# A change to a kernel

A Trainium2 kernel in raw Bass. Each change is traced through the code before it is run; then its result is given, and at the end why.

## The inputs

From the reference program:

~~~python
kernel_name = 'mk_gnn_ffn_d1_gnn_r8_d09e81'
~~~

The reference program's inputs, by name, type and shape:

~~~text
x: float32 [384, 1024]
src: int32 [6144]
dst: int32 [6144]
edge_type_5: int32 [6144]
L0_gnn_edge_type_weights: float32 [4]
L0_gnn_wq: float32 [1024, 1024]
L0_gnn_bq: float32 [1024]
L0_gnn_wk: float32 [1024, 1024]
L0_gnn_bk: float32 [1024]
L0_gnn_wv: float32 [1024, 1024]
L0_gnn_bv: float32 [1024]
L0_gnn_wiq: float32 [1024, 1024]
L0_gnn_biq: float32 [1024]
L0_gnn_wik: float32 [1024, 1024]
L0_gnn_bik: float32 [1024]
L0_gnn_wiv: float32 [1024, 1024]
L0_gnn_biv: float32 [1024]
L0_gnn_wo: float32 [1024, 1024]
L0_gnn_bo: float32 [1024]
L0_ffn_ln_g: float32 [1024]
L0_ffn_ln_b: float32 [1024]
L0_ffn_router_w: float32 [1024, 8]
L0_ffn_eg: float32 [8, 1024]
L0_ffn_eb: float32 [8, 1024]
L0_ffn_W1: float32 [8, 1024, 512]
L0_ffn_b1: float32 [8, 512]
L0_ffn_W2: float32 [8, 1024, 512]
L0_ffn_b2: float32 [8, 512]
L0_ffn_Wo: float32 [8, 512, 1024]
L0_ffn_bo: float32 [8, 1024]
~~~

## The kernel

This version passes the check below. Parts that the changes do not touch are left out, as marked.

~~~python
from contextlib import ExitStack, contextmanager
import numpy as np
import concourse.bass as bass
from concourse import mybir
from concourse.alu_op_type import AluOpType as ALU
F32 = mybir.dt.float32
F32R = mybir.dt.float32r
F16 = mybir.dt.float16
I32 = mybir.dt.int32
U32 = mybir.dt.uint32
ACT = mybir.ActivationFunctionType
AX = mybir.AxisListType.X
P = 128
N = 384
NT = N // P
D = 1024
KT = D // P
HEADS = 16
HD = D // HEADS
EDGES = 6144
EG = EDGES // P
NE = 8
HF = 512
HT = HF // P
EPS = 1e-5
NEG = -1e30
BIG = 3.0e38
CK = 4
CW = 512
CE = CK * CW
GNN_CHUNKS = 7 * 4
EXP_CHUNKS = 6
# ... lines 33 to 38 stand in the diff
        if e < NE:
            order += [(e, 0), (e, 1), (e, 2), (e, 3)]
        if e > 0:
            order += [(e - 1, 4), (e - 1, 5)]
    return order
EXPERT_ORDER = expert_order()
CHUNKS = GNN_CHUNKS + len(EXPERT_ORDER)
RAWS = 7
OUT_LAST = GNN_CHUNKS - 1
# ... lines 48 to 50 left out
SLOT = [c % 3 for c in range(OUT_LAST)] + [4] + [(3, 0, 1, 2, 4)[j % 5] for j in range(len(EXPERT_ORDER))]
RAW = [c % 3 if c < OUT_LAST else (c - OUT_LAST) % 5 if c < LNB_FREE else (5, 6, 3, 4, 0, 1, 2)[(c - LNB_FREE) % RAWS] for c in range(CHUNKS)]
FIRST = GNN_CHUNKS + 5
LAST = (NE - 2, NE - 1)
# ... lines 55 to 60 left out
def gnn_ffn(nc, x, src, dst, ety, srcb, dstb, ew, wg, bcols, bo, lng, lnb, lnbc_in, rw, egc, ebc, wf, b1, b2, be, out):
    ctx = ExitStack()
    with ctx:
        def sem(name):
            return ctx.enter_context(nc.semaphore(name))
        def psum(name, shape, dt=F32):
            return ctx.enter_context(nc.psum_tensor(name, shape, dt))
        def sb(stack, name, shape, dt):
            return stack.enter_context(nc.sbuf_tensor(name, shape, dt))
        raw = sb(ctx, "raw", [P, 3, CE], F32)
        hi = [sb(ctx, f"hi{s}", [P, CE], F32R) for s in range(3)]
        lo = [sb(ctx, f"lo{s}", [P, CE], F32R) for s in range(3)]
        ident = sb(ctx, "ident", [P, P], F32)
        small = sb(ctx, "small", [P, 70], F32)
        gbias = sb(ctx, "gbias", [P, 6, KT], F32)
        gnn = ExitStack()
        with gnn:
# ... lines 78 to 85 stand in the diff
            k_lo = sb(gnn, "k_lo", [P, KT, N], F32R)
# ... lines 87 to 93 stand in the diff
                wterm = sb(early, "wterm", [P, 4, EG], F32)
                dump = sb(early, "dump", [P, EG], F32)
                later = sb(early, "later", [P, WIN * P], F32)
                cols = sb(early, "cols", [P, 3, EG], I32)
                colf = sb(early, "colf", [P, 6, EG], F32)
                bits = sb(early, "bits", [P, 2, EG], I32)
# ... lines 100 to 108 stand in the diff
            with ExitStack() as over:
                over_wo_hi = sb(over, "over_wo_hi", [P, CE], F32R)
            raw3 = sb(ffn, "raw3", [P, CE], F32)
            with ExitStack() as last:
                yg = sb(last, "yg", [P, 2 * NT, D], F32)
            xg = sb(ffn, "xg", [P, 2, D], F32)
            xg_hi = sb(ffn, "xg_hi", [P, 2, KT, P], F32R)
            xg_lo = sb(ffn, "xg_lo", [P, 2, KT, P], F32R)
            xres = sb(ffn, "xres", [P, NT, D], F32)
            raw5 = sb(ffn, "raw5", [P, CE], F32)
            lngb, lnbb = raw5[:, 0:D], raw5[:, D:2 * D]
            x2sg = sb(ffn, "x2sg", [P, 2 * CW], F32)
            x2c, sg, bob = x2sg[:, 0:CW], x2sg[:, CW:2 * CW], x2sg[:, 0:D]
            with ExitStack() as over2:
                over_wo_lo = sb(over2, "over_wo_lo", [P, CE], F32R)
            raw4 = sb(ffn, "raw4", [P, CE], F32)
            raws = [raw[:, j, :] for j in range(3)] + [raw3[:, :], raw4[:, :]]
            brow_f = raws[4]
            hi += [sb(ffn, "hi4", [P, CE], F32R), over_wo_hi]
            lo += [sb(ffn, "lo4", [P, CE], F32R), over_wo_lo]
            with ExitStack() as experts:
                y = sb(experts, "y", [P, 2, D], F32)
            xfb = sb(ffn, "xfb", [P, NT + 1, D], F32)
            xf, u = xfb[:, 0:NT, :], xfb[:, NT, :]
            brow = sb(ffn, "brow", [P, 2 * D], F32R)
            with ExitStack() as router:
                xft = sb(router, "xft", [P, KT, P], F32)
            raws += [raw5[:, :], xfb[:, NT - 1:NT + 1, :].rearrange("p a d -> p (a d)")]
            hh = sb(ffn, "hh", [P, CW], F32)
            with ExitStack() as router2:
                slot_oh = sb(router2, "slot_oh", [P, NE, NT, P], F16)
            ht_hi = sb(ffn, "ht_hi", [P, 2, HT, P], F32R)
            ht_lo = sb(ffn, "ht_lo", [P, 2, HT, P], F32R)
            rws = sb(ffn, "rws", [P, KT, NE], F32)
            egb = sb(ffn, "egb", [P, 2, NE, KT], F32)
            selx = sb(ffn, "selx", [P, 3, P], F32R)
            r8 = sb(ffn, "r8", [P, 12, NT, NE], F32)
            r3 = sb(ffn, "r3", [P, 10, NT], F32)
            sels = sb(ffn, "sels", [P, NE], F32)
            sel16 = sb(ffn, "sel16", [P, NT, NE], F16)
            ones16 = sb(ffn, "ones16", [P, P], F16)
            later16 = sb(ffn, "later16", [P, P], F16)
            slots16 = sb(ffn, "slots16", [P, P], F16)
            tok16 = sb(ffn, "tok16", [P, NT], F16)
# ... lines 153 to 163 left out
        mask_rows = mbuf[0:N * N, :].rearrange("(t p j) o -> p t (j o)", t=NT, p=P)
        ps = psum("ps", [P, 8, CW])
        B = [ps[:, i, :] for i in range(8)]
        raw_ready = [sem(f"raw_ready{s}") for s in range(RAWS)]
# ... lines 168 to 174 stand in the diff
        bank_hi, group_evacuated = sem("bank_hi"), sem("group_evacuated")
        types_ready, base_filled, base_ready, base_stored = sem("types_ready"), sem("base_filled"), sem("base_ready"), sem("base_stored")
# ... lines 177 to 183 stand in the diff
        stored = sem("stored")
        ffn_in, rows_in, ffn_consts, rows_ready = sem("ffn_in"), sem("rows_in"), sem("ffn_consts"), sem("rows_ready")
        resid_ready, var_ready, fr_ready, z_ready = sem("resid_ready"), sem("var_ready"), sem("fr_ready"), sem("z_ready")
        xf_turned, xft_ready, logits_ready, z_stored = sem("xf_turned"), sem("xft_ready"), sem("logits_ready"), sem("z_stored")
        gap_ready, gates_ready, sel_ready, pos_ready = sem("gap_ready"), sem("gates_ready"), sem("sel_ready"), sem("pos_ready")
        slot_oh_ready, tok_summed, tok_ready, rows_u_ready = sem("slot_oh_ready"), sem("tok_summed"), sem("tok_ready"), sem("rows_u_ready")
        u_ready, bw_ready, dve_scaled = sem("u_ready"), sem("bw_ready"), sem("dve_scaled")
        gathered, sel_set = [sem("gathered0"), sem("gathered1")], sem("sel_set")
        xg_turned, xg_scaled, xg_hi_done, xg_lo_done = sem("xg_turned"), sem("xg_scaled"), sem("xg_hi_done"), sem("xg_lo_done")
        x2_clipped, silu_done, h_ready, h_turned, ht_hi_done, ht_lo_done = (
            sem("x2_clipped"), sem("silu_done"), sem("h_ready"), sem("h_turned"), sem("ht_hi_done"), sem("ht_lo_done"))
        y_ready, y_stored = sem("y_ready"), [sem("y_stored0"), sem("y_stored1")]
        y_rows_in = [[sem(f"y_rows_in{j}_{t}") for t in range(NT)] for j in range(2)]
        last_oh, last_oh_turned, last_oh_ready = sem("last_oh"), sem("last_oh_turned"), sem("last_oh_ready")
        slot_gates, y_half, y_hi_done, y_lo_done = sem("slot_gates"), sem("y_half"), sem("y_hi_done"), sem("y_lo_done")
        rows_scaled, tile_added, last_summed, out_ready = sem("rows_scaled"), sem("tile_added"), sem("last_summed"), sem("out_ready")
        most_ready, over_raw, over_cols_in = sem("most_ready"), [sem(f"over_raw{s}") for s in range(3)], sem("over_cols_in")
        over_w_hi, over_w_lo, over_expert, over_z_in = sem("over_w_hi"), sem("over_w_lo"), sem("over_expert"), sem("over_z_in")
        over_sel, over_turned, over_hi, over_lo = sem("over_sel"), sem("over_turned"), sem("over_hi"), sem("over_lo")
        over_up, over_clipped, over_silu, over_h = sem("over_up"), sem("over_clipped"), sem("over_silu"), sem("over_h")
        over_scaled, over_h_turned, over_h_hi, over_h_lo, over_down, over_added = (
            sem("over_scaled"), sem("over_h_turned"), sem("over_h_hi"), sem("over_h_lo"), sem("over_down"), sem("over_added"))
        over_dve = sem("over_dve")
        def f0(e):
            return GNN_CHUNKS + 6 * e - 2
        def up_chunks(e):
            return f0(e) + (2 if e == 0 else 0)
        stat = small[:, 0:36].rearrange("p (t k) -> p t k", t=NT)
# ... lines 212 to 220 stand in the diff
        GATHERS = [(0, 0), (0, 1), (1, 0), (1, 1), (2, 0), (2, 1)]
        YG_SLOT = [0, 2, 4, 1, 3, 5]
        last_rows = raws[RAW[UP_LAST]][:, 0:2 * NT * P].rearrange("p (e t s) -> p e t s", e=2, t=NT)
        last_slots = hi[SLOT[UP_LAST]][:, D:D + 2 * NT * P].rearrange("p (e t s) -> p e t s", e=2, t=NT)
        y_hi = [hi[SLOT[c]][:, 0:D] for c in (UP_LAST, UP_LAST + 1)]
        y_lo = [lo[SLOT[c]][:, 0:D] for c in (UP_LAST, UP_LAST + 1)]
        slot_gate = r3[:, 7, 0:2]
        lg, eq, ranked, oh1, gates, oh2, pos, tmp, posm, over_gate = (r8[:, j, :, :] for j in range(10))
# ... lines 229 to 238 stand in the diff
            return B[4 * half + t]
        def f32(ap):
            return ap.bitcast(F32)
# ... lines 242 to 244 left out
        def crowded(engine, at_end=None):
# ... lines 246 to 254 left out
        def _(sp):
# ... lines 256 to 258 left out
            def load(c):
                if raw_before(c) is not None:
# ... lines 261 to 267 stand in the diff
                    sp.dma_start(mask_rows, mask8[:, :, :]).then_inc(base_stored, 16)
            sp.wait_ge(score_ready, NT * HEADS)
# ... lines 270 to 274 left out
            for a, b in ((rws[:, :, :], rw), (lnbc, lnbc_in), (egb[:, 0, :, :], egc), (egb[:, 1, :, :], ebc)):
                sp.dma_start(a, b).then_inc(ffn_in, 16)
# ... lines 277 to 283 stand in the diff
            for t in range(NT):
                sp.wait_ge(z_ready, t + 1)
# ... lines 286 to 291 left out
            def y_store(e, par):
                sp.wait_ge(y_ready, e + 1)
                sp.dma_start(ybuf[e * CAP:(e + 1) * CAP, :], y[:, par, :]).then_inc(y_stored[par], 16)
# ... lines 295 to 315 left out
            for n in range(2 * NT):
                rows, cut = slice(n % NT * P, (n % NT + 1) * P), slice(n // NT * CW, (n // NT + 1) * CW)
# ... lines 318 to 321 left out
        def _(pool):
# ... lines 323 to 329 left out
            pool.affine_select(out=ident[:, :], in_=ident[:, :], compare_op=ALU.not_equal, fill=1.0, base=0,
                               pattern=[[-1, P]], channel_multiplier=1).then_inc(consts_ready, 1)
            link(pool.memset(later[:, :], 1.0))
            pool.affine_select(out=later[:, :], in_=later[:, :], compare_op=ALU.is_gt, fill=0.0, base=0,
                               pattern=[[1, WIN * P]], channel_multiplier=-1).then_inc(consts_ready, 1)
# ... lines 335 to 341 left out
            for t in range(NT):
                pool.affine_select(out=mask8[:, t, t * P:(t + 1) * P], in_=mask8[:, t, t * P:(t + 1) * P], compare_op=ALU.not_equal,
                                   fill=0.0, base=0, pattern=[[-1, P]], channel_multiplier=1).then_inc(base_filled, 1)
            pool.wait_ge(base_stored, 16)
            for g in range(EG):
                pool.wait_ge(places_ready, g // PIECE + 1)
                if g and g % WIN == 0:
                    pool.wait_ge(scattered, 16 * g)
                pool.indirect_dma_start(out=mbuf[:, :], out_offset=bass.IndirectOffsetOnAxis(ap=bits[:, 1, g:g + 1], axis=0),
# ... lines 351 to 356 stand in the diff
                                        pattern=[[-1, NE]], channel_multiplier=1))
            pool.memset(ones16[:, :], 1.0).then_inc(ffn_consts, 1)
            link(pool.memset(later16[:, :], 1.0))
            pool.affine_select(out=later16[:, :], in_=later16[:, :], compare_op=ALU.is_gt, fill=0.0, base=0,
                               pattern=[[1, P]], channel_multiplier=-1).then_inc(ffn_consts, 1)
            pool.iota(slots16[:, :], pattern=[[1, P]], base=0, channel_multiplier=0,
                      allow_small_or_imprecise_dtypes=True).then_inc(ffn_consts, 1)
            pool.iota(tok16[:, :], pattern=[[P, NT]], base=0, channel_multiplier=1,
                      allow_small_or_imprecise_dtypes=True).then_inc(ffn_consts, 1)
            pool.iota(r8[:, 10, :, :], pattern=[[0, NT], [-1, NE]], base=NE, channel_multiplier=0,
# ... lines 367 to 383 stand in the diff
            for t in range(NT):
                pool.wait_ge(var_ready, 2 * t + 1)
# ... lines 386 to 432 left out
        def _(act):
# ... lines 434 to 442 left out
            def split_hi(c):
                act.wait_ge(raw_ready[RAW[c]], 16 * raw_loads(c))
                if before(c):
                    act.wait_ge(chunk_used, before(c))
                act.activation(hi[SLOT[c]][:, :], raws[RAW[c]], ACT.Copy).then_inc(hi_done, 1)
# ... lines 448 to 453 left out
            for half, t in X_HALVES:
                act.wait_ge(x_turned, 2 * t + half + 1)
                act.activation(xt_hi[:, CK * half:CK * (half + 1), t * P:(t + 1) * P],
                               x_bank(t, half).rearrange("p (k n) -> p k n", k=CK), ACT.Copy).then_inc(x_hi, 1)
            split_hi(1)
# ... lines 459 to 486 stand in the diff
                    link(act.activation(ewb[:, 1, :], ewb[:, 1, :], ACT.Exp, scale=-1.0))
                    act.activation(ewb[:, 1, :], ewb[:, 1, :], ACT.Ln, bias=1.0).then_inc(types_ready, 1)
# ... lines 489 to 508 stand in the diff
                if t:
                    act.wait_ge(logits_ready, t)
                for a in range(2):
                    act.wait_ge(xf_turned, 2 * t + a + 1)
                    act.activation(xft[:, 4 * a:4 * a + 4, :].rearrange("p k n -> p (k n)"), B[6 + a], ACT.Copy).then_inc(xft_ready, 1)
                if t == NT - 1:
                    split_hi(32)
                act.wait_ge(fr_ready, 2 * t + 2)
                act.activation(xf[:, t, :], xf[:, t, :], ACT.Identity, scale=fr[:, t, 6:7], bias=fr[:, t, 5:6]).then_inc(z_ready, 1)
# ... lines 518 to 521 left out
            act.activation(r3[:, 9, :], r3[:, 7, :], ACT.Sigmoid, scale=-1.0).then_inc(gates_ready, 1)
# ... lines 523 to 570 left out
            for half in range(2):
                act.wait_ge(y_half, half + 1)
                act.wait_ge(chunk_used, UP_LAST + 2)
                act.activation(y_hi[1][:, half * CW:(half + 1) * CW], y[:, 1, half * CW:(half + 1) * CW], ACT.Copy,
                               scale=slot_gate[:, 1:2]).then_inc(y_hi_done, 1)
            with crowded(act) as e:
# ... lines 577 to 581 left out
                for t in range(1, NT):
                    step = e * (NT - 1) + t
# ... lines 584 to 595 left out
        def _(dve):
# ... lines 597 to 601 left out
            def split_lo(c):
                dve.wait_ge(hi_done, c + 1)
                dve.tensor_tensor(lo[SLOT[c]][:, :], raws[RAW[c]], f32(hi[SLOT[c]][:, :]), ALU.subtract).then_inc(lo_done, 1)
# ... lines 605 to 612 left out
            def x_rest(n):
                half, t = X_HALVES[n]
                dve.wait_ge(x_hi, n + 1)
                cut = (slice(None), slice(CK * half, CK * (half + 1)), slice(t * P, (t + 1) * P))
# ... lines 617 to 628 left out
            def evac(i):
                m, h = HALVES[i]
                group = i
                n0 = sum(NT if NAMES[HALVES[j][0]] == "v2" else 4 for j in range(i))
# ... lines 633 to 641 stand in the diff
                for b in range(4):
                    o = 4 * h + b
                    dve.wait_ge(bank_hi, n0 + b + 1)
                    ins = dve.scalar_tensor_tensor(out=tl[:, o, :], in0=banks(group)[b][:, 0:N], scalar=gbias[:, m, o:o + 1],
                                                   in1=f32(th[:, o, :]), op0=ALU.add, op1=ALU.subtract)
                ins.then_inc(group_evacuated, 1)
            def edge_columns():
# ... lines 649 to 652 left out
                dve.wait_ge(consts_ready, 4)
# ... lines 654 to 670 left out
            def duplicates(q):
# ... lines 672 to 676 left out
                for j in range(PIECE):
                    g = q * PIECE + j
                    width = (WIN - g % WIN) * P
                    ins = dve.scalar_tensor_tensor(out=eqt[:, j % 2, 0:width], in0=keyb[:, j * P:j * P + width],
                                                   scalar=colf[:, 2, g:g + 1], in1=later[:, 0:width], op0=ALU.is_equal,
                                                   op1=ALU.mult, accum_out=colf[:, 3, g:g + 1])
                    link(ins)
                part = slice(q * PIECE, (q + 1) * PIECE)
# ... lines 685 to 739 stand in the diff
                for h in range(2):
                    ins = dve.bn_stats(stat[:, h, :], src[:, h * CW:(h + 1) * CW])
                link(ins)
                link(dve.bn_aggr(to, stat.rearrange("p a b -> p (a b)")))
            def centre(t, h):
                cut = slice(h * CW, (h + 1) * CW)
                dve.scalar_tensor_tensor(out=u[:, cut], in0=xres[:, t, cut], scalar=fmv[:, t, 0:1], in1=lngb[:, cut],
                                         op0=ALU.subtract, op1=ALU.mult).then_inc(u_ready, 1)
# ... lines 748 to 750 left out
            for t in range(NT):
                dve.wait_ge(resid_ready, t + 1)
                for h in range(2):
                    cut = slice(h * CW, (h + 1) * CW)
# ... lines 755 to 776 left out
                dve.tensor_scalar(fr[:, t, 1:2], fmv[:, t, 3:4], EPS, None, ALU.add).then_inc(var_ready, 1)
                if t == 0:
                    dve.wait_ge(ffn_in, 16 * 10)
                    link(dve.tensor_copy(brow[:, :], brow_f[:, :]))
                    dve.tensor_tensor(brow[32:48, :], brow_f[32:48, :], f32(brow[32:48, :]), ALU.subtract).then_inc(rows_ready, 1)
                elif t == 1:
                    split_lo(GNN_CHUNKS + 1)
            order, first_row = r8[:, 10, :, :], r8[:, 11, :, :]
            m1, m2, mx = r3[:, 0, :], r3[:, 1, :], r3[:, 2, :]
            def wide(v):
                return v.unsqueeze(2).to_broadcast([P, NT, NE])
            def largest(values, top, onehot):
                link(dve.tensor_reduce(top, values, AX, ALU.max))
                link(dve.tensor_tensor(eq, values, wide(top), ALU.is_equal))
# ... lines 791 to 794 left out
            dve.wait_ge(logits_ready, NT)
# ... lines 796 to 799 left out
            dve.tensor_tensor(sel16[:, :, :], oh1, oh2, ALU.add).then_inc(sel_ready, 1)
# ... lines 801 to 817 left out
            early = (slice(None), slice(None), slice(0, LAST[0]))
# ... lines 819 to 931 left out
            with crowded(dve) as e:
# ... lines 933 to 938 left out
                for t in range(1, NT):
                    step = e * (NT - 1) + t
# ... lines 941 to 960 left out
        def _(pe):
            def three(o, a, b, first, last):
                for n, (s, m) in enumerate(((0, 0), (0, 1), (1, 0))):
                    ins = pe.matmul(o, a[s], b[m], start=first and n == 0, stop=last and n == 2)
                return ins
# ... lines 966 to 975 left out
            def weight(c, k, cut=slice(0, CW)):
                w = slice(k * CW + cut.start, k * CW + cut.stop)
                return hi[SLOT[c]][:, w], lo[SLOT[c]][:, w]
            def half(i, parts=(0, 1)):
                m, h = HALVES[i]
                group = i
                if group >= 2:
                    pe.wait_ge(group_evacuated, group - 1)
                for part in parts:
                    c = 2 * i + part
                    wait_lo(pe, c)
                    if i == 0:
                        pe.wait_ge(x_lo, NT * (part + 1))
# ... lines 989 to 999 stand in the diff
                                            k == 0, k == KT - 1)
                        else:
                            for b in range(4):
# ... lines 1003 to 1048 stand in the diff
                for k in range(KT):
                    if k % 4 == 0:
                        pe.wait_ge(u_ready, 2 * t + k // 4 + 1)
# ... lines 1052 to 1056 left out
                    if t == NT - 1 and k == 0:
                        ins.then_inc(chunk_used, 1)
# ... lines 1059 to 1061 left out
                ins.then_inc(logits_ready, 1)
            for t in range(NT):
                tok = slice(t * P, (t + 1) * P)
                for h in range(2):
                    for k in range(KT):
# ... lines 1067 to 1073 stand in the diff
                                    k == 0, k == KT - 1)
                        if t == NT - 1 and (h, k) in ((0, CK), (1, 0), (1, CK - 1)):
                            ins.then_inc(chunk_used, 1)
# ... lines 1077 to 1182 left out
            with crowded(pe) as e:
                pe.wait_ge(over_sel, e + 1)
                pe.wait_ge(over_w_lo, e * EXP_CHUNKS + EXP_CHUNKS)
                for t in range(1, NT):
                    step = e * (NT - 1) + t
# ... lines 1188 to 1238 left out
~~~

## The check

Each version is built for the chip and then run in the instruction-level simulator with its race detector on. The run must end, and the outputs must be finite and agree with the reference within bounds. A version can fail by a data race, a semaphore race, a deadlock, NaN or inf, wrong values, a read of memory that it has not written, or a refusal by the build. The simulator fills memory that was never written with NaN and refuses most reads of bytes that still belong to an earlier tile.

## Change 1, to the kernel above

~~~diff
--- before.py
+++ after.py
@@ -33,6 +33,10 @@
 CAP = P
 WIN = 4
 PIECE = 12
+PAIRS = HEADS // 2
+STEPS = PAIRS * NT
+PR = 4
+ATS = 5
 def expert_order():
     order = []
     for e in range(NE + 1):
@@ -78,8 +82,9 @@
             with ExitStack() as before_v:
                 xt_hi = sb(before_v, "xt_hi", [P, KT, N], F32R)
                 xt_lo = sb(before_v, "xt_lo", [P, KT, N], F32R)
-            v_hi = sb(gnn, "v_hi", [P, NT, D], F32R)
-            v_lo = sb(gnn, "v_lo", [P, NT, D], F32R)
+                src_i = sb(before_v, "src_i", [P, 2, PIECE * P], I32)
+            v_hi = sb(gnn, "v_hi", [P, NT, PAIRS, 3 * HD], F32R)
+            v_lo = sb(gnn, "v_lo", [P, NT, PAIRS, 3 * HD], F32R)
             t_hi = sb(gnn, "t_hi", [P, KT, N], F32R)
             t_lo = sb(gnn, "t_lo", [P, KT, N], F32R)
             k_hi = sb(gnn, "k_hi", [P, KT, N], F32R)
@@ -87,7 +92,6 @@
             mask8 = sb(gnn, "mask8", [P, NT, N], F32)
             with ExitStack() as early:
                 xin = sb(early, "xin", [P, NT, D], F32)
-                src_i = sb(early, "src_i", [P, 2, PIECE * P], I32)
                 dst_i = sb(early, "dst_i", [P, 2, PIECE * P], I32)
                 keyb = sb(early, "keyb", [P, PIECE * P], F32)
                 eqt = sb(early, "eqt", [P, 2, WIN * P], F32)
@@ -100,9 +104,8 @@
                 ewb = sb(early, "ewb", [P, 4, 4], F32)
             q_hi = sb(gnn, "q_hi", [P, KT, N], F32R)
             q_lo = sb(gnn, "q_lo", [P, KT, N], F32R)
-            pr = sb(gnn, "pr", [P, 3, NT, N], F32)
-            at_hi = sb(gnn, "at_hi", [P, 2, NT, N], F32R)
-            at_lo = sb(gnn, "at_lo", [P, 2, NT, N], F32R)
+            pr = sb(gnn, "pr", [P, PR, NT, N], F32)
+            at_hi, at_lo = (s[SLOT[OUT_LAST - 1]][:, 0:ATS * N].rearrange("p (a n) -> p a n", a=ATS) for s in (hi, lo))
         with ExitStack() as ffn:
             hi.append(sb(ffn, "hi3", [P, CE], F32R))
             lo.append(sb(ffn, "lo3", [P, CE], F32R))
@@ -168,7 +171,7 @@
         hi_done, lo_done, chunk_used = sem("hi_done"), sem("lo_done"), sem("chunk_used")
         x_in = [sem(f"x_in{t}") for t in range(NT)]
         edges_in, bias_in, keys_in = sem("edges_in"), sem("bias_in"), [sem("keys_in0"), sem("keys_in1")]
-        consts_ready = sem("consts_ready")
+        consts_ready, zeros_ready = sem("consts_ready"), sem("zeros_ready")
         stats_ready, rstd_ready, pool_chain = sem("stats_ready"), sem("rstd_ready"), sem("pool_chain")
         normed, x_turned, x_hi, x_lo = sem("normed"), sem("x_turned"), sem("x_hi"), sem("x_lo")
         dve_chain, act_chain = sem("dve_chain"), sem("act_chain")
@@ -177,7 +180,7 @@
         places_ready, scattered, mask_in = sem("places_ready"), sem("scattered"), sem("mask_in")
         score_ready, score_max, exp_done, normalised = (
             sem("score_ready"), sem("score_max"), sem("exp_done"), sem("normalised"))
-        inverse_ready = sem("inverse_ready")
+        inverse_ready, v_summed, v_lo_done = sem("inverse_ready"), sem("v_summed"), sem("v_lo_done")
         p_turned, at_hi_done, at_lo_done = sem("p_turned"), sem("at_hi_done"), sem("at_lo_done")
         o_ready, o_hi_done, o_lo_done = sem("o_ready"), sem("o_hi_done"), sem("o_lo_done")
         proj_ready, resid_in = sem("proj_ready"), sem("resid_in")
@@ -212,9 +215,7 @@
         mv = small[:, 36:42].rearrange("p (t k) -> p t k", t=NT)
         rs = small[:, 42:48]
         halfneg = small[:, 48:49]
-        negmax = small[:, 52:61].rearrange("p (b i) -> p b i", b=3)
-        rsum = small[:, 61:70].rearrange("p (b i) -> p b i", b=3)
-        rinv = small[:, 0:9].rearrange("p (b i) -> p b i", b=3)
+        negmax, rsum, rinv = (small[:, PR * NT * n:PR * NT * (n + 1)].rearrange("p (b i) -> p b i", b=PR) for n in range(3))
         SCALE8 = 1.0 / 8.0
         HALVES = [(m, h) for m in range(6) for h in range(2)]
         NAMES = ["k1", "k2", "q1", "q2", "v1", "v2"]
@@ -229,10 +230,18 @@
         SUM_BANKS = [(0, 1), (5, 6), (2, 7)]
         LOGITS = [B[0][:, 0:NE], B[0][:, NE:2 * NE], B[3][:, 4 * NE:5 * NE]]
         TOK_BANK = [B[2], B[4]] + [B[7]] * (NE - 2)
-        SCORES, TURNED = B[3:6], [B[1], B[2], B[0]]
+        SCORES, TURNED, MIXED = B[3:7], [B[2], B[0], B[1]], B[7]
+        def scored(g, a):
+            return 2 * (g // NT) + a, g % NT
+        def at_slot(h, j):
+            return (NT * h + j) % ATS
+        def heads_of_v(part, t, h):
+            return part[:, t, CK * h:CK * (h + 1), :].rearrange("p c (a d) -> p c a d", a=3)[:, :, 0:3:2, :]
+        def by_head(bank):
+            return bank.rearrange("p (c a d) -> p c a d", c=CK, a=2)
         def banks(group):
             if group == 11:
-                return [B[6], B[7], B[0]]
+                return [B[7], B[0], B[1]]
             return B[0:4] if group % 2 == 0 else B[4:8]
         X_HALVES = [(half, t) for half in range(2) for t in range(NT)]
         def x_bank(t, half):
@@ -261,7 +270,7 @@
                     wait_lo(sp, raw_before(c))
                 srcw = wg[c] if c < GNN_CHUNKS else wf[EXPERT_ORDER[c - GNN_CHUNKS][0], EXPERT_ORDER[c - GNN_CHUNKS][1]]
                 sp.dma_start(raws[RAW[c]], srcw).then_inc(raw_ready[RAW[c]], 16)
-            for c in range(GNN_CHUNKS + 2):
+            for c in range(GNN_CHUNKS + 1):
                 load(c)
                 if c == 3:
                     sp.wait_ge(base_ready, 1)
@@ -277,7 +286,7 @@
             for r in (0, 32):
                 for a, cut in ((b1, slice(0, CW)), (b2, slice(CW, 2 * CW)), (be, slice(D, 2 * D))):
                     sp.dma_start(brow_f[r:r + NE, cut], a).then_inc(ffn_in, 16)
-            for c in (GNN_CHUNKS + 2, GNN_CHUNKS + 4, GNN_CHUNKS + 5):
+            for c in (GNN_CHUNKS + 1, GNN_CHUNKS + 2, GNN_CHUNKS + 4, GNN_CHUNKS + 5):
                 load(c)
             sp.wait_ge(rows_ready, 1)
             load(GNN_CHUNKS + 3)
@@ -351,6 +360,9 @@
                                         in_=colf[:, 5, g:g + 1], in_offset=None).then_inc(scattered, 16)
             pool.wait_ge(scattered, 16 * EG)
             pool.dma_start(mask8[:, :, :], mask_rows).then_inc(mask_in, 16)
+            pool.wait_ge(chunk_used, 20)
+            for part in (v_hi, v_lo):
+                pool.memset(f32(part[:, :, :, HD:2 * HD]), 0.0).then_inc(zeros_ready, 1)
             link(pool.memset(sels[:, :], 0.0))
             for base in (0, -32):
                 link(pool.affine_select(out=sels[:, :], in_=sels[:, :], compare_op=ALU.not_equal, fill=1.0, base=base,
@@ -367,17 +379,17 @@
                       allow_small_or_imprecise_dtypes=True).then_inc(ffn_consts, 1)
             pool.iota(r8[:, 11, :, :], pattern=[[0, NT], [CAP, NE]], base=0, channel_multiplier=0,
                       allow_small_or_imprecise_dtypes=True).then_inc(ffn_consts, 1)
-            for h in range(HEADS):
-                for i in range(NT):
-                    if i < 2:
-                        pool.wait_ge(inverse_ready, 2 * h + i + 1)
-                    pool.tensor_scalar(pr[:, h % 3, i, :], pr[:, h % 3, i, :], rinv[:, h % 3, i:i + 1], None,
+            for g in range(STEPS):
+                pool.wait_ge(inverse_ready, g + 1)
+                for a in range(2):
+                    h, i = scored(g, a)
+                    pool.tensor_scalar(pr[:, h % PR, i, :], pr[:, h % PR, i, :], rinv[:, h % PR, i:i + 1], None,
                                        ALU.mult).then_inc(normalised, 1)
             def add_bias(t):
                 pool.tensor_tensor(xres[:, t, :], xres[:, t, :], bob, ALU.add).then_inc(resid_ready, 1)
             pool.wait_ge(resid_in, 16 * 6)
             add_bias(0)
-            pool.wait_ge(o_ready, HEADS)
+            pool.wait_ge(o_ready, PAIRS)
             pool.memset(brow_f[:, :], 0.0).then_inc(rows_in, 1)
             for t in range(1, NT):
                 add_bias(t)
@@ -459,28 +471,41 @@
             def evac(i):
                 m, h = HALVES[i]
                 group = i
-                act.wait_ge(chunk_used, 2 * i + 2)
                 if NAMES[m] == "v2":
                     for t in range(NT):
-                        act.activation(v_hi[:, t, h * CW:(h + 1) * CW], banks(group)[t][:, :], ACT.Copy).then_inc(bank_hi, 1)
+                        if group < 11 or t == NT - 1:
+                            act.wait_ge(chunk_used, 2 * i + 2)
+                        else:
+                            act.wait_ge(v_summed, t + 1)
+                        act.activation(heads_of_v(v_hi, t, h), by_head(banks(group)[t]), ACT.Copy).then_inc(bank_hi, 1)
+                        if group == 11 and t < 2:
+                            exp(5, t)
                     return
+                act.wait_ge(chunk_used, 2 * i + 2)
                 to = {"v1": t_hi, "k1": t_hi, "q1": t_hi, "k2": k_hi, "q2": q_hi}[NAMES[m]]
                 for b in range(4):
                     o = 4 * h + b
                     act.activation(to[:, o, :], banks(group)[b][:, 0:N], ACT.Identity,
                                    bias=gbias[:, m, o:o + 1]).then_inc(bank_hi, 1)
-            def exps(h):
-                for i in range(NT):
-                    act.wait_ge(score_max, NT * h + i + 1)
-                    act.activation(pr[:, h % 3, i, :], pr[:, h % 3, i, :], ACT.Exp, scale=-1.0,
-                                   bias=negmax[:, h % 3, i:i + 1], accum_out=rsum[:, h % 3, i:i + 1]).then_inc(exp_done, 1)
+            def exp(g, a):
+                if g >= STEPS:
+                    return
+                h, i = scored(g, a)
+                act.wait_ge(score_max, 2 * g + a + 1)
+                act.activation(pr[:, h % PR, i, :], pr[:, h % PR, i, :], ACT.Exp, scale=-1.0,
+                               bias=negmax[:, h % PR, i:i + 1], accum_out=rsum[:, h % PR, i:i + 1]).then_inc(exp_done, 1)
             for i in range(12):
                 if i == 11:
-                    exps(0)
+                    for g, a in ((0, 0), (0, 1), (1, 0), (1, 1)):
+                        exp(g, a)
                 split_hi(2 * i + 2)
                 if i == 11:
-                    exps(1)
+                    for g, a in ((2, 0), (2, 1), (3, 0), (3, 1)):
+                        exp(g, a)
                 split_hi(2 * i + 3)
+                if i == 11:
+                    exp(4, 0)
+                    exp(4, 1)
                 if i == 0:
                     act.wait_ge(bias_in, 32)
                     link(act.activation(ewb[:, 1, :], ewb[:, 0, :], ACT.Abs))
@@ -489,20 +514,33 @@
                 if i < 4:
                     keys(i)
                 evac(i)
-            for h in range(HEADS + 1):
-                if h == 3:
-                    split_hi(OUT_LAST - 1)
-                if h < HEADS:
-                    for j in range(NT):
-                        act.wait_ge(p_turned, NT * h + j + 1)
-                        act.activation(at_hi[:, h % 2, j, :], TURNED[j][:, 0:N], ACT.Copy).then_inc(at_hi_done, 1)
-                if h + 2 < HEADS:
-                    exps(h + 2)
-                if h >= 1:
-                    o, rows = h - 1, slice(HD * ((h - 1) % 2), HD * ((h - 1) % 2) + HD)
-                    act.wait_ge(o_ready, o + 1)
-                    act.activation(t_hi[rows, o // 2, :], B[6 + o % 2][rows, 0:N], ACT.Identity,
-                                   bias=gbias[rows, 5, o // 2:o // 2 + 1]).then_inc(o_hi_done, 1)
+            def turned_hi_half(h, j):
+                act.wait_ge(p_turned, NT * h + j + 1)
+                act.activation(at_hi[:, at_slot(h, j), :], TURNED[j][:, 0:N], ACT.Copy).then_inc(at_hi_done, 1)
+            def mixed_hi(p):
+                act.wait_ge(o_ready, p + 1)
+                act.activation(t_hi[:, p, :], MIXED[:, 0:N], ACT.Identity, bias=gbias[:, 5, p:p + 1]).then_inc(o_hi_done, 1)
+            for p in range(PAIRS):
+                one, two, g = 2 * p, 2 * p + 1, NT * (p + 1)
+                turned_hi_half(one, 0)
+                if p:
+                    exp(g + 1, 1)
+                turned_hi_half(one, 1)
+                if p:
+                    mixed_hi(p - 1)
+                turned_hi_half(one, 2)
+                if p:
+                    exp(g + 2, 0)
+                turned_hi_half(two, 0)
+                if p:
+                    exp(g + 2, 1)
+                turned_hi_half(two, 1)
+                exp(g + 3, 0)
+                turned_hi_half(two, 2)
+                exp(g + 3, 1)
+                exp(g + 4, 0)
+            mixed_hi(PAIRS - 1)
+            split_hi(OUT_LAST - 1)
             split_hi(OUT_LAST)
             split_hi(GNN_CHUNKS)
             for t in range(NT):
@@ -633,9 +671,14 @@
                 if NAMES[m] == "v2":
                     for t in range(NT):
                         dve.wait_ge(bank_hi, n0 + t + 1)
-                        cut = (slice(None), t, slice(h * CW, (h + 1) * CW))
-                        ins = dve.tensor_tensor(v_lo[cut], banks(group)[t][:, :], f32(v_hi[cut]), ALU.subtract)
-                    ins.then_inc(group_evacuated, 1)
+                        ins = dve.tensor_tensor(heads_of_v(v_lo, t, h), by_head(banks(group)[t]), f32(heads_of_v(v_hi, t, h)),
+                                                ALU.subtract)
+                        if group == 11:
+                            ins.then_inc(v_lo_done, 1)
+                            if t < 2:
+                                inverse(4 + t)
+                    if group < 11:
+                        ins.then_inc(group_evacuated, 1)
                     return
                 th, tl = {"v1": (t_hi, t_lo), "k1": (t_hi, t_lo), "q1": (t_hi, t_lo), "k2": (k_hi, k_lo),
                           "q2": (q_hi, q_lo)}[NAMES[m]]
@@ -685,55 +728,76 @@
                 link(dve.scalar_tensor_tensor(out=colf[:, 3, part], in0=colf[:, 3, part], scalar=0.0, in1=colf[:, 4, part],
                                               op0=ALU.is_gt, op1=ALU.mult))
                 dve.tensor_tensor(bits[:, 1, part], colf[:, 2, part], colf[:, 3, part], ALU.add).then_inc(places_ready, 1)
-            def maxima(h):
-                if h >= 3:
-                    dve.wait_ge(p_turned, NT * (h - 2))
-                for i in range(NT):
-                    dve.wait_ge(score_ready, NT * h + i + 1)
-                    dve.tensor_tensor_reduce(out=pr[:, h % 3, i, :], in0=SCORES[i][:, 0:N], in1=mask8[:, i, :],
-                                             scale=-SCALE8, scalar=BIG, op0=ALU.add, op1=ALU.min,
-                                             accum_out=negmax[:, h % 3, i:i + 1]).then_inc(score_max, 1)
-            def inverse(h, tiles, done):
-                dve.wait_ge(exp_done, NT * h + done)
-                dve.reciprocal(rinv[:, h % 3, tiles], rsum[:, h % 3, tiles]).then_inc(inverse_ready, 1)
-            FIRST_TILE, OTHERS = (slice(0, 1), 1), (slice(1, NT), NT)
+            def maximum(g, a):
+                if g >= STEPS:
+                    return
+                h, i = scored(g, a)
+                if h >= PR:
+                    dve.wait_ge(p_turned, NT * (h - PR + 1))
+                dve.wait_ge(score_ready, 2 * g + a + 1)
+                dve.tensor_tensor_reduce(out=pr[:, h % PR, i, :], in0=SCORES[2 * (g % 2) + a][:, 0:N], in1=mask8[:, i, :],
+                                         scale=-SCALE8, scalar=BIG, op0=ALU.add, op1=ALU.min,
+                                         accum_out=negmax[:, h % PR, i:i + 1]).then_inc(score_max, 1)
+            def inverse(g):
+                if g >= STEPS:
+                    return
+                h, i = scored(g, 0)
+                dve.wait_ge(exp_done, 2 * g + 2)
+                dve.reciprocal(rinv[:, h % PR:h % PR + 2, i], rsum[:, h % PR:h % PR + 2, i]).then_inc(inverse_ready, 1)
             for i in range(12):
                 if i == 11:
                     dve.wait_ge(mask_in, 16)
-                    maxima(0)
-                    inverse(0, *FIRST_TILE)
-                    inverse(0, *OTHERS)
+                    for g, a in ((0, 0), (0, 1), (1, 0), (1, 1)):
+                        maximum(g, a)
+                    inverse(0)
                 split_lo(2 * i + 2)
                 if i == 11:
-                    maxima(1)
-                    inverse(1, *FIRST_TILE)
-                    inverse(1, *OTHERS)
+                    inverse(1)
+                    for g, a in ((2, 0), (2, 1), (3, 0), (3, 1)):
+                        maximum(g, a)
+                    inverse(2)
                 split_lo(2 * i + 3)
+                if i == 11:
+                    inverse(3)
+                    for g, a in ((4, 0), (4, 1), (5, 0), (5, 1)):
+                        maximum(g, a)
                 if i == 0:
                     edge_columns()
                 if 1 <= i < 5:
                     duplicates(i - 1)
                 evac(i)
-            for h in range(HEADS + 2):
-                if h + 2 < HEADS:
-                    maxima(h + 2)
-                if h >= 2:
-                    o, rows = h - 2, slice(HD * (h % 2), HD * (h % 2) + HD)
-                    dve.wait_ge(o_hi_done, o + 1)
-                    dve.scalar_tensor_tensor(out=t_lo[rows, o // 2, :], in0=B[6 + h % 2][rows, 0:N],
-                                             scalar=gbias[rows, 5, o // 2:o // 2 + 1], in1=f32(t_hi[rows, o // 2, :]),
-                                             op0=ALU.add, op1=ALU.subtract).then_inc(o_lo_done, 1)
-                if h == 3:
-                    split_lo(OUT_LAST - 1)
-                if h < HEADS:
-                    for j in range(NT):
-                        if j == NT - 1 and h + 2 < HEADS:
-                            inverse(h + 2, *FIRST_TILE)
-                        dve.wait_ge(at_hi_done, NT * h + j + 1)
-                        dve.tensor_tensor(at_lo[:, h % 2, j, :], TURNED[j][:, 0:N], f32(at_hi[:, h % 2, j, :]),
-                                          ALU.subtract).then_inc(at_lo_done, 1)
-                if h + 2 < HEADS:
-                    inverse(h + 2, *OTHERS)
+            def turned_lo_half(h, j):
+                dve.wait_ge(at_hi_done, NT * h + j + 1)
+                dve.tensor_tensor(at_lo[:, at_slot(h, j), :], TURNED[j][:, 0:N], f32(at_hi[:, at_slot(h, j), :]),
+                                  ALU.subtract).then_inc(at_lo_done, 1)
+            def mixed_lo(p):
+                dve.wait_ge(o_hi_done, p + 1)
+                dve.scalar_tensor_tensor(out=t_lo[:, p, :], in0=MIXED[:, 0:N], scalar=gbias[:, 5, p:p + 1], in1=f32(t_hi[:, p, :]),
+                                         op0=ALU.add, op1=ALU.subtract).then_inc(o_lo_done, 1)
+            for p in range(PAIRS):
+                one, two, g = 2 * p, 2 * p + 1, NT * (p + 1)
+                turned_lo_half(one, 0)
+                if p:
+                    inverse(g + 1)
+                turned_lo_half(one, 1)
+                if p:
+                    mixed_lo(p - 1)
+                    maximum(g + 2, 0)
+                turned_lo_half(one, 2)
+                if p:
+                    maximum(g + 2, 1)
+                maximum(g + 3, 0)
+                turned_lo_half(two, 0)
+                if p:
+                    inverse(g + 2)
+                maximum(g + 3, 1)
+                turned_lo_half(two, 1)
+                maximum(g + 4, 0)
+                turned_lo_half(two, 2)
+                inverse(g + 3)
+                maximum(g + 4, 1)
+            mixed_lo(PAIRS - 1)
+            split_lo(OUT_LAST - 1)
             split_lo(OUT_LAST)
             split_lo(GNN_CHUNKS)
             def both_stats(src, stat, to):
@@ -989,11 +1053,23 @@
                     if NAMES[m][1] == "2":
                         pe.wait_ge(group_evacuated, 2 * (m - 1) + part + 1)
                     act_hi, act_lo = (t_hi, t_lo) if NAMES[m][1] == "2" else (xt_hi, xt_lo)
+                    if (i, part) == (11, 1):
+                        for t in range(NT):
+                            tok = slice(t * P, (t + 1) * P)
+                            for kk in range(CK):
+                                k = CK * part + kk
+                                ins = three(banks(group)[t][:, :], (act_hi[:, k, tok], act_lo[:, k, tok]), weight(c, kk),
+                                            False, k == KT - 1)
+                            ins.then_inc(v_summed if t < NT - 1 else chunk_used, 1)
+                            if t == 0:
+                                step(4)
+                                step(5)
+                        continue
                     for kk in range(CK):
                         k = CK * part + kk
                         if NAMES[m] == "v2":
                             for t in range(NT):
-                                if group == 11 and k == 0 and t == NT - 1:
+                                if group == 11 and k == 0 and t == 1:
                                     pe.wait_ge(group_evacuated, 11)
                                 tok = slice(t * P, (t + 1) * P)
                                 ins = three(banks(group)[t][:, :], (act_hi[:, k, tok], act_lo[:, k, tok]), weight(c, kk),
@@ -1003,46 +1079,61 @@
                                 ins = three(banks(group)[b][:, 0:N], weight(c, kk, slice(b * P, (b + 1) * P)),
                                             (act_hi[:, k, :], act_lo[:, k, :]), k == 0, k == KT - 1)
                     ins.then_inc(chunk_used, 1)
-            def scores(h):
-                rows = slice(HD * (h % 2), HD * (h % 2) + HD)
+            def step(g):
+                if g >= STEPS:
+                    return
+                p, i = g // NT, g % NT
+                tok = slice(i * P, (i + 1) * P)
+                if g >= 2:
+                    pe.wait_ge(score_max, 2 * g - 2)
+                for n, (qs, ks) in enumerate(((q_hi, k_hi), (q_hi, k_lo), (q_lo, k_hi))):
+                    for a in range(2):
+                        rows = slice(HD * a, HD * (a + 1))
+                        ins = pe.matmul(SCORES[2 * (g % 2) + a][:, 0:N], qs[rows, p, tok], ks[rows, p, :], start=n == 0, stop=n == 2)
+                        if n == 2:
+                            ins.then_inc(score_ready, 1)
+            def turn(h, j):
+                if j == 0:
+                    pe.wait_ge(normalised, 2 * NT * (h // 2) + 2 * NT - 1 + h % 2)
+                if h > 0:
+                    pe.wait_ge(at_lo_done, NT * (h - 1) + j + 1)
+                elif j > 0:
+                    pe.wait_ge(v_lo_done, j + 1)
                 for i in range(NT):
-                    if h > 0:
-                        pe.wait_ge(score_max, 3 * (h - 1) + i + 1)
-                    tok = slice(i * P, (i + 1) * P)
-                    three(SCORES[i][:, 0:N], (q_hi[rows, h // 2, tok], q_lo[rows, h // 2, tok]),
-                          (k_hi[rows, h // 2, :], k_lo[rows, h // 2, :]), True, True).then_inc(score_ready, 1)
-            def turn(h):
-                pe.wait_ge(normalised, NT * (h + 1))
-                for j in range(NT):
-                    if h > 0:
-                        pe.wait_ge(at_lo_done, 3 * (h - 1) + j + 1)
-                    for i in range(NT):
-                        ins = pe.transpose(TURNED[j][:, i * P:(i + 1) * P], pr[:, h % 3, i, j * P:(j + 1) * P], ident[:, :])
-                    ins.then_inc(p_turned, 1)
-            def attend(h):
-                if h >= 2:
-                    pe.wait_ge(o_lo_done, h - 1)
-                pair = slice((h // 2) * P, (h // 2 + 1) * P)
-                for j in range(NT):
-                    pe.wait_ge(at_lo_done, 3 * h + j + 1)
-                    ins = three(B[6 + h % 2][:, 0:N], (v_hi[:, j, pair], v_lo[:, j, pair]),
-                                (at_hi[:, h % 2, j, :], at_lo[:, h % 2, j, :]), j == 0, j == NT - 1)
-                ins.then_inc(o_ready, 1)
+                    ins = pe.transpose(TURNED[j][:, i * P:(i + 1) * P], pr[:, h % PR, i, j * P:(j + 1) * P], ident[:, :])
+                ins.then_inc(p_turned, 1)
+            def attend(h, j):
+                if j == 0 and h % 2 == 0 and h >= 2:
+                    pe.wait_ge(o_lo_done, h // 2)
+                pe.wait_ge(at_lo_done, NT * h + j + 1)
+                slot, beside = at_slot(h, j), slice(HD * (h % 2), HD * (h % 2) + P)
+                ins = three(MIXED[:, 0:N], (v_hi[:, j, h // 2, beside], v_lo[:, j, h // 2, beside]), (at_hi[:, slot, :], at_lo[:, slot, :]),
+                            (h % 2, j) == (0, 0), (h % 2, j) == (1, NT - 1))
+                if (h % 2, j) == (1, NT - 1):
+                    ins.then_inc(o_ready, 1)
             for i in range(11):
                 half(i)
-            scores(0)
+            step(0)
+            step(1)
             half(11, (0,))
-            scores(1)
+            step(2)
+            step(3)
             half(11, (1,))
-            scores(2)
-            pe.wait_ge(group_evacuated, 12)
-            for h in range(HEADS + 1):
-                if h < HEADS:
-                    turn(h)
-                if h >= 1:
-                    attend(h - 1)
-                if h + 3 < HEADS:
-                    scores(h + 3)
+            pe.wait_ge(zeros_ready, 2)
+            for p in range(PAIRS):
+                for j in range(NT):
+                    if p:
+                        attend(2 * p - 1, j)
+                    turn(2 * p, j)
+                if p:
+                    step(NT * (p + 1) + 2)
+                step(NT * (p + 2))
+                for j in range(NT):
+                    turn(2 * p + 1, j)
+                    attend(2 * p, j)
+                step(NT * (p + 2) + 1)
+            for j in range(NT):
+                attend(HEADS - 1, j)
             def router(t):
                 if t == 0:
                     pe.wait_ge(ffn_in, 16 * 10)
@@ -1067,7 +1158,7 @@
                         if t == 0:
                             wait_lo(pe, 24 + 2 * h + k // CK)
                             if h == 0:
-                                pe.wait_ge(o_lo_done, 2 * k + 2)
+                                pe.wait_ge(o_lo_done, k + 1)
                         elif k == 2 and h == 1:
                             router(t - 1)
                         ins = three(B[2 * t + h], (t_hi[:, k, tok], t_lo[:, k, tok]), weight(24 + 2 * h + k // CK, k % CK),
~~~

### Trace

1. The hunks, in order.
- Constants `PAIRS=8`, `STEPS=24`, `PR=4`, `ATS=5`.
- SBUF: `src_i` moves under `before_v`. `v_hi`/`v_lo` become `[P,3,8,192]`. `pr` gets 4 slots. `at_hi`/`at_lo` become views of `hi[2]`/`lo[2]`.
- Semaphores `zeros_ready`, `v_summed`, `v_lo_done`.
- `small` views `negmax, rsum, rinv` at columns 0:36.
- PSUM: scores B3..B6, transposes B2,B0,B1, `MIXED` B7, group 11 on B7,B0,B1.
- SP: `load(29)` moves behind the row loads.
- Pool: zero memsets after `chunk_used` 20, and scaling by step.
- ACT, DVE and PE: pairwise attention. The projection waits `o_lo_done >= k+1`.

2. Score steps. `scored(g,a)` gives heads 2p and 2p+1, tile g%3. There are 24*2=48 increments, so SP's `score_ready, NT * HEADS` is met. Steps 0 and 1 use B3..B6, and half(10) part 1 has waited `group_evacuated` 10, so group 9 is out. Step 4 waits `score_max` 6, i.e. steps 0..2, which frees B3,B4. Step 23 waits 44, i.e. steps 0..21. This closes.

3. Does group 11 deadlock? PE sums t=0, then issues steps 4 and 5, which need `score_max` 6 and 8. DVE gives these before `split_lo(25)`. ACT's `exp(4,*)` needs maxima 9 and 10, which DVE issues before its evac. `inverse(4)` waits `exp_done` 10, reached before ACT's evac, and `inverse(5)` waits 12, reached by `exp(5,1)` inside t=1. No cycle.

4. Transposes. `turn(0,0)` waits `normalised` 5. Pool's order is (0,0),(1,0),(0,1),(1,1),(0,2), so head 0 is complete at 5, and head 1 needs 6. B2 held group 10, evacuated before group 11's t=1 under `group_evacuated, 11`. B0 waits `v_lo_done` 2 and B1 waits 3, matching t=1 and t=2.

5. `at` slots. Slot 2 of `hi` last held chunk 23 (23%3=2). 5*384=1920 of 2048 columns, in bounds. ACT's first write follows `p_turned` 1, which follows PE's matmuls on chunk 23; matmuls complete in order. `split_hi(26)` overwrites it only after `mixed_hi(7)`, i.e. `o_ready` 8, the last attend. Reuse of a slot after five tiles: (h,j) has number 3h+j. Tile 5 (turn(1,2)) overwrites tile 0, read by `attend(0,0)`, issued before turn(1,2). Tile 8 is turn(2,2), replacing tile 3, read by `attend(1,0)` before it. Safe.

6. Zero block. Even heads take columns 0:128, `[v|0]`, and odd heads 64:192, `[0|v]`. One accumulation runs from (0,0) to (1,2) over 128 rows. `zeros_ready` 2 is waited before the first attend. The arithmetic is right.

7. Gnn layout, in bytes from the start of `gnn`. `xt_hi` 0, `xt_lo` 12288, `src_i` 24576..36864, then freed. `v_hi` is 3*8*192*4=18432 bytes, 0..18432; `v_lo` 18432..36864. `t_hi` 36864..49152, `t_lo` 49152..61440, `k_hi` to 73728, `k_lo` to 86016, `mask8` to 90624, `q_hi` to 102912, `q_lo` to 115200, `pr` to 133632. Do the zeros clobber live bytes? `chunk_used` 20 ends v1's reads of `xt`, and Pool's `places_ready` waits end `src_i`'s use. `pr` over `bits` is covered by `mask_in`.

8. The `ffn` stack starts at the same address, since `gnn` has been left. `hi3` 0, `lo3` 8192, `raw3` 16384..24576, `xg` to 32768, `xg_hi` to 40960, `xg_lo` to 49152, `xres` 12288 bytes: 49152..61440. `raw5` to 69632, `x2sg` to 73728, `raw4` to 81920, `hi4` to 90112, `lo4` to 98304. So who owns 49152..61440? Before the change, `v` was 12288 bytes per part, `t_lo` was 36864..49152, and `xres` lay exactly over `k_hi`, which is dead after the last score. Now `xres` lies exactly over `t_lo`.

9. When is `xres` written? SP waits `score_ready, NT * HEADS`; its following five lines are left out. Pool runs `pool.wait_ge(resid_in, 16 * 6)` and then `add_bias(0)`, which reads and writes `xres[:, 0, :]`, and only after that `pool.wait_ge(o_ready, PAIRS)`. Nothing printed orders this after the attention or projection. Meanwhile `mixed_lo(p)` writes `t_lo[:, p, :]` up to p=7, after `o_hi_done` 8. PE reads `t_lo[:, k, tok]` in the projection for all t. Bytes of `xres` tile 0 are 49152..53248, i.e. `t_lo` k=0,1 and part of 2.

10. Could a hidden wait in SP order it? That would have to put the residual DMAs after the last projection matmul on `t_lo`. The printed Pool side gives no sign of it: its first bias add was placed before the `o_ready` wait, and these SP lines did not change, while the old overlay needed only the score wait. `add_bias(1)` and `add_bias(2)` follow `o_ready` 8 only, and that precedes `mixed_lo(7)`, which waits `o_hi_done` 8. Nor does Pool wait on `o_lo_done` or `proj_ready` in the printed lines. The accesses are unordered.

11. Remaining places. `raw5` and `bob` fall on `k_hi`, dead after 48 scores. `rws` at 133120 overlaps the end of `pr` slot 3; its DMA follows left-out lines, so it stays undecided. `brow_f` falls on `k_lo`, memset after `o_ready`. `hi4` and `hi3` are filled after `mixed_hi(7)`. `rinv` at 24:36 is clear of `mv` at 36.

12. Space. Ctx is 73728+512+280+192=74712. Gnn reaches 208344, below about 212,800; the `ffn` stack is unchanged. The build has no reason to refuse.

13. Weighing. The attention schedule, banks and counts hold. Widening `v` by 12288 bytes moved `t_lo` under `xres`. The residual load and Pool's bias adds write bytes that DVE writes and PE reads, with no ordering wait. Wrong projection values would follow too, but the detector should report the unordered accesses first. The forecast is a data race.

Verdict before the run: it fails with a data race (chance of passing: 7 in 100).

### Result

The version failed with a data race.

~~~text
RaceCondition: Single-core race (core 0)
WRITE(xres) without proper synchronization with prior op WRITE(t_lo) which is DVE instruction #326, but this WRITE is only synchronized with DVE instructions through #319. The current op is SDMA packets on HWDGE queue of SP (qSPDynamicHW) engines 0,1,2,3,4,5,6,7,8,9,10,11,12,13,14,15 (#34 on engine 0).
Prior Instruction I-2131 : DVE TensorScalarPtr wait:S[o_hi_done]>=6 out=[dt.float32r@t_lo_set+1920:[[3072, 128], [1, 384]]] in=[dt.float32@ps_set+3584:[[4096, 128], [1, 384]], dt.float32@gbias_set+45:[[48, 128], [1, 1]], dt.float32@t_hi_set+1920:[[3072, 128], [1, 384]]] op0=AluOpType.add reverse0=False op1=AluOpType.subtract reverse1=False apply_transpose=False is_tensor_scalar_addr=False is_scalar_tensor_tensor=True is_tensor_tensor_scan=False negate_second_output=False  update:S[o_lo_done]++1
Current Instruction I-114 :  SP DMACopy out=[dt.float32@xres_set+1024:[[3072, 128], [1, 1024]]] in=[dt.float32@in_x_set+131072:[[1024, 128], [1, 1024]]] queue=qSPDynamicHW mode=Copy oob_is_err=True cce_op=AluOpType.bypass single_packet=False ant_dge_precooked=True  update:S[resid_in]+=16
~~~

## Trying a fix

Steps 8 and 9 found it: DMA I-114 (`xres` tile 1) against I-2131 (`t_lo`, p=5). `xres`, `raw5` and `x2sg` need `k` beneath. Waiting out the projection would deadlock on `router(t - 1)`, so `t` and `k` return 12288 bytes lower, two `v_lo` tiles moving over `dst_i`.

~~~diff
--- before.py
+++ after.py
@@ -83,7 +83,5 @@
                 xt_hi = sb(before_v, "xt_hi", [P, KT, N], F32R)
                 xt_lo = sb(before_v, "xt_lo", [P, KT, N], F32R)
-                src_i = sb(before_v, "src_i", [P, 2, PIECE * P], I32)
-            v_hi = sb(gnn, "v_hi", [P, NT, PAIRS, 3 * HD], F32R)
-            v_lo = sb(gnn, "v_lo", [P, NT, PAIRS, 3 * HD], F32R)
+            v_a = sb(gnn, "v_a", [P, NT + 1, PAIRS, 3 * HD], F32R)
             t_hi = sb(gnn, "t_hi", [P, KT, N], F32R)
             t_lo = sb(gnn, "t_lo", [P, KT, N], F32R)
@@ -93,4 +91,5 @@
             with ExitStack() as early:
                 xin = sb(early, "xin", [P, NT, D], F32)
+                src_i = sb(early, "src_i", [P, 2, PIECE * P], I32)
                 dst_i = sb(early, "dst_i", [P, 2, PIECE * P], I32)
                 keyb = sb(early, "keyb", [P, PIECE * P], F32)
@@ -105,4 +104,7 @@
             q_hi = sb(gnn, "q_hi", [P, KT, N], F32R)
             q_lo = sb(gnn, "q_lo", [P, KT, N], F32R)
+            v_b = sb(gnn, "v_b", [P, NT - 1, PAIRS, 3 * HD], F32R)
+            v_hi = [v_a[:, t, :, :] for t in range(NT)]
+            v_lo = [v_a[:, NT, :, :]] + [v_b[:, t, :, :] for t in range(NT - 1)]
             pr = sb(gnn, "pr", [P, PR, NT, N], F32)
             at_hi, at_lo = (s[SLOT[OUT_LAST - 1]][:, 0:ATS * N].rearrange("p (a n) -> p a n", a=ATS) for s in (hi, lo))
@@ -237,5 +239,5 @@
             return (NT * h + j) % ATS
         def heads_of_v(part, t, h):
-            return part[:, t, CK * h:CK * (h + 1), :].rearrange("p c (a d) -> p c a d", a=3)[:, :, 0:3:2, :]
+            return part[t][:, CK * h:CK * (h + 1), :].rearrange("p c (a d) -> p c a d", a=3)[:, :, 0:3:2, :]
         def by_head(bank):
             return bank.rearrange("p (c a d) -> p c a d", c=CK, a=2)
@@ -362,5 +364,5 @@
             pool.dma_start(mask8[:, :, :], mask_rows).then_inc(mask_in, 16)
             pool.wait_ge(chunk_used, 20)
-            for part in (v_hi, v_lo):
+            for part in (v_a, v_b):
                 pool.memset(f32(part[:, :, :, HD:2 * HD]), 0.0).then_inc(zeros_ready, 1)
             link(pool.memset(sels[:, :], 0.0))
@@ -1108,5 +1110,5 @@
                 pe.wait_ge(at_lo_done, NT * h + j + 1)
                 slot, beside = at_slot(h, j), slice(HD * (h % 2), HD * (h % 2) + P)
-                ins = three(MIXED[:, 0:N], (v_hi[:, j, h // 2, beside], v_lo[:, j, h // 2, beside]), (at_hi[:, slot, :], at_lo[:, slot, :]),
+                ins = three(MIXED[:, 0:N], (v_hi[j][:, h // 2, beside], v_lo[j][:, h // 2, beside]), (at_hi[:, slot, :], at_lo[:, slot, :]),
                             (h % 2, j) == (0, 0), (h % 2, j) == (1, NT - 1))
                 if (h % 2, j) == (1, NT - 1):
~~~

`v_a` fills the 24576 bytes of `xt`, so `t` lies under the late `xg` tiles and `k` under `xres`, `raw5` and `x2sg`. `v_b` covers `dst_i`, likely dead by `places_ready`; `pr` and the 133632-byte total stay put. The open risk is `rws` over `pr`, likely ordered by `rows_in`, as old `at_lo` lay there too. A pass is more likely than not. Chance of passing: 80 in 100.

The patched version passed the check.

The run reports no race, so the new layout is ordered; a chip was not tried. It cures the fault without added waits, giving up `src_i` under `before_v` and one tensor for each of `v_hi` and `v_lo`. "need `k` beneath" is too strong: `q_hi` and `q_lo` are dead after the 48 scores too. The orders over `dst_i` and over `pr` were guesses at left-out lines; `rws` and the start of `egb` still overlap `pr`.

## Why change 1 failed

A wait protects a reused byte where it covers the last use of the tensor beneath. `score_ready, NT * HEADS` covers the last read of `k_hi`, over which `xres` lay before the change; it covers neither the last `mixed_lo` writes, p=5 in the message among them, nor the projection. A chip would be harmed: residual rows or projection operands are overwritten. The Trainium skill's page "Trainium Architecture — The Big Picture" calls unsynchronised concurrent access to the same memory a real hazard.

The trace in hindsight. The forecast was right; steps 7 to 9 decided it. Step 9 rested on left-out SP lines, and step 10 guessed that they held no later wait; the message settles both by showing the copy ordered only through an earlier DVE instruction. Step 11 left `rws` at 133120 open. Recounted, it occupies 133120..133376, inside `pr` slot 3 (129024..133632). The patched version keeps that overlap and passed, so it raises no race there. The original kernel had `at_lo` on those bytes, which fits a left-out wait behind the attention.

To carry over. When a buffer changes size or place in a stack whose bytes a later stack reuses, recompute every offset that it moves, and for each new overlap check that the later tensor's writes are ordered after the last use of the buffer now beneath them.
